# Graph-attention layer with pre-norm, ELU and residual, hand-synchronised over five engines and pipelined across batches

A Trainium2 kernel in raw Bass, reviewed for correctness before it was run.

## The reference

~~~python
import numpy as np
import jax
import jax.numpy as jnp
def _softmax(x, axis=-1):
    return jax.nn.softmax(x, axis=axis)
def _gelu(x):
    return jax.nn.gelu(x, approximate=True)
def _silu(x):
    return jax.nn.silu(x)
def _sigmoid(x):
    return jax.nn.sigmoid(x)
def _layernorm(x, axis=-1, eps=1e-5):
    m = jnp.mean(x, axis=axis, keepdims=True)
    v = jnp.var(x, axis=axis, keepdims=True)
    return (x - m) / jnp.sqrt(v + eps)
def _scatter_add(tgt, idx, src, axis=0):
    return tgt.at[idx].add(src)
def _segment_sum(src, seg, n):
    return jax.ops.segment_sum(src, seg, n)
kernel_name = 'mk_adj_preln_d1_adj_256_011546'
def setup_inputs(seed: int = 0):
    np.random.seed(seed)
    _w = jnp.asarray
    def _rec_inputs():
        import jax
        import jax.numpy as jnp
        _gk = jax.random.key(seed)
        x = -0.0005207 + 1.001 * jax.random.normal(jax.random.fold_in(_gk, 1), (8, 2048, 256), jnp.float32)
        _a = jax.random.bernoulli(jax.random.fold_in(_gk, 2), 0.00195312, (8, 2048, 2048))
        adj = _a.astype(jnp.int32)
        return x, adj
    x, adj = _rec_inputs()
    def _L0_gnn_setup():
        import jax, jax.numpy as jnp
        import numpy as np
        ALPHA = 0.2
        MASK_FILL = -9000000000000000.0
        key = jax.random.key(seed)
        k1, k2, k3, k4 = jax.random.split(key, 4)
        bs, N, fin, fout = (4, 2048, 256, 256)
        h = jax.random.normal(k1, (bs, N, fin), dtype=jnp.float32)
        attn_mask = jax.random.randint(k2, (bs, N, N), 0, 2, dtype=jnp.int32)
        W = jax.random.normal(k3, (fin, fout), dtype=jnp.float32) * 0.0884
        a = jax.random.normal(k4, (2 * fout, 1), dtype=jnp.float32) * 0.105
        return {'h': h, 'attn_mask': attn_mask, 'W': W, 'a': a}
    _L0_gnn_all = _L0_gnn_setup()
    _L0_gnn_in = {k: v for k, v in _L0_gnn_all.items() if k in ('W', 'a', )}
    del _L0_gnn_all
    return {
        "x": x,
        "adj": adj,
        "L0_gnn_W": _L0_gnn_in["W"],
        "L0_gnn_a": _L0_gnn_in["a"],
    }
def reference(x, adj, L0_gnn_W, L0_gnn_a):
    import jax
    import jax.numpy as jnp
    def _L0_gnn_ref(h, attn_mask, W, a):
        import jax, jax.numpy as jnp
        import numpy as np
        ALPHA = 0.2
        MASK_FILL = -9000000000000000.0
        fout = W.shape[1]
        Wh = jnp.einsum('bnf,fo->bno', h, W)
        a1 = a[:fout, 0]
        a2 = a[fout:, 0]
        f1 = Wh @ a1
        f2 = Wh @ a2
        e = f1[:, :, None] + f2[:, None, :]
        e = jnp.where(e >= 0, e, ALPHA * e)
        attention = jnp.where(attn_mask > 0, e, MASK_FILL)
        attention = jax.nn.softmax(attention, axis=1)
        h_prime = jnp.einsum('bij,bjo->bio', attention, Wh)
        return jax.nn.elu(h_prime)
    h = jnp.maximum(_layernorm(x, axis=-1), 0.0)
    x = x + _L0_gnn_ref(h, adj, L0_gnn_W, L0_gnn_a)
    return x
_drawn_inputs = setup_inputs
def setup_inputs(seed=0):
    import zlib
    import numpy as np
    out = dict(_drawn_inputs(seed))
    spreads = {}
    factors = {}
    for name, (base, spread) in spreads.items():
        noise = np.random.default_rng([zlib.crc32(name.encode()), seed]).standard_normal(out[name].shape)
        drawn = base * np.exp(spread * noise) if base else spread * noise
        out[name] = jnp.asarray(drawn.astype(out[name].dtype))
    for name, factor in factors.items():
        out[name] = (out[name] * factor).astype(out[name].dtype)
    return out
~~~

## The kernel

A first version; none has passed the check yet.

The kernel computes layer norm, ReLU, the projection, column-wise masked softmax attention, ELU and the residual for eight graphs of 2048 nodes. Source nodes j sit on partitions so that the softmax over i is a row operation, and the mask is added as 2^56 through tensor-engine transposes. Products are kept near fp32 accuracy by splitting operands into fp16 high and low parts. Half of the outputs accumulate directly in four PSUM banks. The other half is stored and multiplied eight chunks at a time, and projection of the next batch runs fifteen to seventeen chunks ahead.

~~~python
from contextlib import ExitStack
from math import log
import concourse.bass as bass
from concourse import mybir
ALU = mybir.AluOpType
ACT = mybir.ActivationFunctionType
AX_X = mybir.AxisListType.X
F32 = mybir.dt.float32
F16 = mybir.dt.float16
BF16 = mybir.dt.bfloat16
I32 = mybir.dt.int32
ABSMAX = bass.bass_isa.ReduceOp.absmax
P = 128
ALPHA = 0.2
EPS = 1e-5
NOT_AN_EDGE = 2.0 ** 56
P_BITS = 14
W_TOP = 16.0
def graph_attention(nc, x, adj, W, a, out):
    B, N, F = x.shape
    FO = W.shape[1]
    C = N // P
    HALF = N // 2
    NB = HALF // P
    G = C // 2
    KC = F // P
    FW = FO + 2
    R = 4
    assert F == FO == 256 and C == 16 and NB == 8 and G == 8
    with ExitStack() as ctx:
        def sb(name, shape, dt):
            return ctx.enter_context(nc.sbuf_tensor(name, shape, dt))
        def psum(name, shape, dt):
            return ctx.enter_context(nc.psum_tensor(name, shape, dt))
        def sem(name):
            return ctx.enter_context(nc.semaphore(name))
        raw = sb("raw", [P, 2, C, P], I32)
        neg = sb("neg", [P, 2, C, P], BF16)
        f1_row = sb("f1_row", [P, N], F32)
        f1_row_leaky = sb("f1_row_leaky", [P, N], F32)
        prob = sb("prob", [P, 2, N], F32)
        direct = sb("direct", [P, 2, 2, HALF], F16)
        stored = sb("stored", [P, 2, G, 2, HALF], F16)
        wh = sb("wh", [P, C, FO], F32)
        v = sb("v", [P, C, 2, FO], F16)
        part = sb("part", [P, NB, FO], F32)
        z_direct = sb("z_direct", [P, NB, FO], F32)
        z_st = sb("z_st", [P, R, FO], F32)
        elu = sb("elu", [P, R, FO], F32)
        x_in = sb("x_in", [P, 2, F], F32)
        y = sb("y_st", [P, R, FO], F32)
        xn = sb("xn", [P, 2, F], F32)
        h_t = sb("h_t", [P, 2, 2, KC, P], F16)
        f12 = sb("f12", [P, C, 2], F32)
        f1_rest = sb("f1_rest", [P, 2, C], F32)
        f1_cols = sb("f1_cols", [P, 3, C], BF16)
        f1_parts = sb("f1_parts", [3 * C, P], BF16)
        pick = sb("pick", [3 * C, C, P], BF16)
        ident = sb("ident", [P, P], F32)
        ident_b = sb("ident_b", [P, P], BF16)
        w_flat, w_abs, a_flat, a_abs = (prob[:, 0, i * 512:(i + 1) * 512] for i in range(4))
        w_nat = w_flat.rearrange("p (k o) -> p k o", k=KC)
        a_row = a_flat.rearrange("p (s o) -> p s o", s=2)
        w_cat = prob[:, 1, 0:KC * FW].rearrange("p (k o) -> p k o", k=KC)
        w_hi = sb("w_hi", [P, KC, FW], F16)
        w_lo = sb("w_lo", [P, KC, FW], F16)
        tops = sb("tops", [P, 8], F32)
        stats = sb("stats", [P, 2, 6], F32)
        mv = sb("mv", [P, 2, 2], F32)
        var_eps = sb("var_eps", [P, 2], F32)
        rstd = sb("rstd", [P, 2], F32)
        minus_half = sb("minus_half", [P, 1], F32)
        top = sb("top", [P, 2, 2], F32)
        shift = sb("shift", [P, 2], F32)
        total = sb("total", [P, 2], F32)
        inv_total = sb("inv_total", [P, 2], F32)
        acc = psum("acc", [P, NB, FO], F32)
        acc_st = psum("acc_st", [P, 512], F32)
        tp = psum("tp", [P, 2, 512], F32)
        pre = psum("pre", [P, 512], F32)
        tp_b = [tp[:, h, :].bitcast(BF16) for h in range(2)]
        raw_in = [sem(f"raw_in{i}") for i in range(2)]
        x_in_s = [sem(f"x_in_s{i}") for i in range(2)]
        x_res_in = [sem(f"x_res_in{i}") for i in range(R)]
        y_out = [sem(f"y_out{i}") for i in range(R)]
        w_in = sem("w_in")
        ident_0 = sem("ident_0")
        ident_f = sem("ident_f")
        ident_ready = sem("ident_ready")
        pick_ready = sem("pick_ready")
        const_ready = sem("const_ready")
        set_v = sem("set_v")
        w_max = sem("w_max")
        w_max_all = sem("w_max_all")
        w_ready = sem("w_ready")
        neg_ready = sem("neg_ready")
        tp_ready = sem("tp_ready")
        half_ready = sem("half_ready")
        row_scores = sem("row_scores")
        shift_ready = sem("shift_ready")
        prob_ready = sem("prob_ready")
        hi_direct = sem("hi_direct")
        hi_stored = sem("hi_stored")
        lo_direct = sem("lo_direct")
        lo_stored = sem("lo_stored")
        inv_ready = sem("inv_ready")
        v_hi = sem("v_hi")
        v_ready = sem("v_ready")
        direct_done = sem("direct_done")
        stored_done = sem("stored_done")
        part_ready = sem("part_ready")
        z_stored = sem("z_stored")
        z_direct_ready = sem("z_direct_ready")
        z_neg_ready = sem("z_neg_ready")
        z_exp = sem("z_exp")
        elu_ready = sem("elu_ready")
        y_ready = sem("y_ready")
        stats_s = sem("stats_s")
        mv_s = sem("mv_s")
        var_s = sem("var_s")
        rstd_s = sem("rstd_s")
        xn_ready = sem("xn_ready")
        xt_ready = sem("xt_ready")
        ht_hi = sem("ht_hi")
        ht_ready = sem("ht_ready")
        wh_ps = sem("wh_ps")
        f_ready = sem("f_ready")
        wh_ready = sem("wh_ready")
        f1_chain = sem("f1_chain")
        f1_tp = sem("f1_tp")
        f1_parts_ready = sem("f1_parts_ready")
        f1_piece = sem("f1_piece")
        f1_row_ready = sem("f1_row_ready")
        f1_scaled = sem("f1_scaled")
        passed_dve = sem("passed_dve")
        passed_pool = sem("passed_pool")
        passed_pe = sem("passed_pe")
        passed_sp = sem("passed_sp")
        k_out = tops[:, 5:6]
        k_f = tops[:, 6:7]
        LAST = B * C - 1
        def walk(eng, step):
            for j in range(-1, C):
                step(-1, j, -C + j)
            for j in range(C - 1):
                step(0, j, j)
            with eng.Fori(1, B - 1) as b:
                for j in range(-1, C - 1):
                    step(b, j, C + j)
            for j in range(-1, C):
                step(B - 1, j, LAST + 1 - C + j)
            for j in range(C):
                step(B, j, LAST + 1 + j)
        def chunk(s):
            return 0 <= s <= LAST
        def wait(eng, sem, count):
            if not isinstance(count, int) or count > 0:
                eng.wait_ge(sem, count)
        BEGUN = {**{q + 1: [q] for q in range(7)}, 8: [7, 8], 9: [9, 10], 10: [11], 11: [12], 12: [13], 13: [14, 15]}
        def begun(j, s):
            return BEGUN.get(j, []) if s >= C else []
        def output_rows(b, i):
            r = (NB + i if i < NB else i - NB) * P
            return b - 1, slice(r, r + P)
        def h_prime(i):
            return z_st[:, i % R, :] if i < NB else z_direct[:, i - NB, :]
        block = ctx.enter_context(nc.Block())
        @block.sync
        def _(sp):
            sp.dma_start(w_nat, W.rearrange("(k p) o -> p k o", p=P)).then_inc(w_in, 16)
            sp.dma_start(a_flat,
                         a.rearrange("o one -> one o").to_broadcast([P, 2 * FO])).then_inc(w_in, 16)
            def step(b, j, s):
                t = C * b + j
                if chunk(s + 17):
                    wait(sp, xn_ready, t + 16)
                    c = j + 17
                    sp.dma_start(x_in[:, c % 2, :], x[b + c // C, c % C * P:(c % C + 1) * P, :]
                                 ).then_inc(x_in_s[c % 2], 16)
                if chunk(s + 2):
                    wait(sp, neg_ready, t + 1)
                    c = j + 2
                    sp.dma_start(raw[:, c % 2], adj[b + c // C].rearrange("(c p) j -> p c j", p=P)[
                        :, :, c % C * P:(c % C + 1) * P]).then_inc(raw_in[c % 2], 16)
                for i in begun(j, s):
                    wait(sp, y_out[i % R], 16 * (R * (b - 1) + i // R))
                    sp.sem_inc(passed_sp, 1)
                    bo, rows = output_rows(b, i)
                    sp.dma_start(y[:, i % R, :], x[bo, rows, :]).then_inc(x_res_in[i % R], 16)
                for i in begun(j - 1, s):
                    sp.wait_ge(y_ready, C * (b - 1) + i + 1)
                    bo, rows = output_rows(b, i)
                    sp.dma_start(out[bo, rows, :], y[:, i % R, :]).then_inc(y_out[i % R], 16)
            walk(sp, step)
            for i in range(R):
                sp.wait_ge(y_out[i], 16 * R * B)
        @block.tensor
        def _(pe):
            def step(b, j, s):
                t = C * b + j
                if chunk(s + 15):
                    pe.wait_ge(ht_ready, t + 16)
                    if s == -15:
                        pe.wait_ge(w_ready, 1)
                    h = h_t[:, (j + 15) % 2]
                    terms = [(h_hilo, w, k) for h_hilo, w in ((0, w_hi), (0, w_lo), (1, w_hi)) for k in range(KC)]
                    for m, (part_h, w, k) in enumerate(terms):
                        last = nc.tensor.matmul(pre[:, 0:FW], h[:, part_h, k, :], w[:, k, :],
                                                start=(m == 0), stop=(m == len(terms) - 1))
                    last.then_inc(wh_ps, 1)
                if j == 0 and chunk(s):
                    pe.wait_ge(f1_chain, 5 * (b + 1))
                    wait(pe, half_ready, 2 * t)
                    if s == 0:
                        pe.wait_ge(pick_ready, 1)
                    pe.wait_ge(ident_ready, 1)
                    pe.sem_inc(passed_pe, 1)
                    nc.tensor.transpose(tp_b[0][0:3 * C, 0:P], f1_cols[:].rearrange("p s c -> p (s c)"),
                                        ident_b[:]).then_inc(f1_tp, 1)
                    pe.wait_ge(f1_parts_ready, b + 1)
                    for piece in range(4):
                        if piece >= 2:
                            pe.wait_ge(f1_scaled, 4 * b + piece - 1)
                        for m in range(4):
                            last = nc.tensor.matmul(tp[:, piece % 2, m * P:(m + 1) * P], pick[:, 4 * piece + m, :],
                                                    f1_parts[:], start=True, stop=True)
                        last.then_inc(f1_piece, 1)
                if chunk(s):
                    pe.wait_ge(neg_ready, t + 1)
                    if s == 0:
                        pe.wait_ge(ident_ready, 1)
                    for h in range(2):
                        wait(pe, half_ready, 2 * (t - 1) + h + 1)
                        if j == 0:
                            pe.wait_ge(f1_scaled, 4 * b + 3 + h)
                        for m in range(NB):
                            last = nc.tensor.transpose(tp_b[h][:, m * P:(m + 1) * P], neg[:, j % 2, h * NB + m, :],
                                                       ident_b[:])
                        last.then_inc(tp_ready, 1)
                if G <= s - 1 <= LAST + G:
                    ju = (j - 1) % C
                    q = ju % G
                    group = (ju // G + 1) % 2
                    pe.wait_ge(lo_stored, t - 1 - q)
                    if s - 1 > G:
                        if 1 <= ju <= G:
                            pe.wait_ge(z_stored, G * (b + (j - 1) // C - 1) + ju)
                        elif ju == 0:
                            pe.wait_ge(part_ready, G * (b + (j - 1) // C))
                        else:
                            pe.wait_ge(part_ready, G * (b + (j - 1) // C) + ju - G)
                    for c in range(G):
                        p_st = stored[:, group, c]
                        v_c = v[:, group * G + c]
                        rows = slice(q * P, (q + 1) * P)
                        nc.tensor.matmul(acc_st[:, 0:FO], p_st[:, 0, rows], v_c[:, 0, :], start=(c == 0), stop=False)
                        nc.tensor.matmul(acc_st[:, 0:FO], p_st[:, 0, rows], v_c[:, 1, :], start=False, stop=False)
                        last = nc.tensor.matmul(acc_st[:, 0:FO], p_st[:, 1, rows], v_c[:, 0, :], start=False,
                                                stop=(c == G - 1))
                    last.then_inc(stored_done, 1)
                if chunk(s + 16):
                    pe.wait_ge(xn_ready, t + 17)
                    wait(pe, wh_ready, t + 16)
                    if s == -16:
                        pe.wait_ge(ident_f, 1)
                    for k in range(KC):
                        last = nc.tensor.transpose(pre[:, k * P:(k + 1) * P], xn[:, j % 2, k * P:(k + 1) * P], ident[:])
                    last.then_inc(xt_ready, 1)
                if chunk(s - 1):
                    ju = (j - 1) % C
                    pe.wait_ge(lo_direct, t)
                    pe.wait_ge(v_ready, t)
                    if ju == 0:
                        wait(pe, z_direct_ready, b + (j - 1) // C)
                    p_d = direct[:, ju % 2]
                    for m in range(NB):
                        rows = slice(m * P, (m + 1) * P)
                        nc.tensor.matmul(acc[:, m, :], p_d[:, 0, rows], v[:, ju, 0, :],
                                         start=(ju == 0 and m % 2 == 0), stop=False, skip_group_check=True)
                        nc.tensor.matmul(acc[:, m, :], p_d[:, 0, rows], v[:, ju, 1, :],
                                         start=False, stop=False, skip_group_check=True)
                        last = nc.tensor.matmul(acc[:, m, :], p_d[:, 1, rows], v[:, ju, 0, :],
                                                start=False, stop=(ju == C - 1), skip_group_check=True)
                    last.then_inc(direct_done, 1)
            walk(pe, step)
        @block.scalar
        def _(act):
            def step(b, j, s):
                t = C * b + j
                if j == 0 and chunk(s):
                    for piece in range(4):
                        cols = slice(piece * 512, (piece + 1) * 512)
                        act.wait_ge(f1_piece, 4 * b + piece + 1)
                        nc.scalar.copy(f1_row[:, cols], tp[:, piece % 2, :]).then_inc(f1_row_ready, 1)
                        nc.scalar.mul(f1_row_leaky[:, cols], tp[:, piece % 2, :], ALPHA).then_inc(f1_scaled, 1)
                if chunk(s):
                    act.wait_ge(half_ready, 2 * t + 2)
                    act.wait_ge(shift_ready, t + 1)
                    wait(act, inv_ready, t - 1)
                    nc.scalar.activation(prob[:, j % 2, :], prob[:, j % 2, :], ACT.Exp, scale=-1.0,
                                         bias=shift[:, j % 2:j % 2 + 1],
                                         accum_out=total[:, j % 2:j % 2 + 1]).then_inc(prob_ready, 1)
                if chunk(s):
                    act.wait_ge(prob_ready, t + 1)
                    wait(act, direct_done, t - 1)
                    nc.scalar.copy(direct[:, j % 2, 0, :], prob[:, j % 2, 0:HALF]).then_inc(hi_direct, 1)
                    if j % G == 0:
                        wait(act, stored_done, t - G)
                    nc.scalar.copy(stored[:, j % C // G, j % G, 0, :], prob[:, j % 2, HALF:N]).then_inc(hi_stored, 1)
                if chunk(s + 15):
                    act.wait_ge(wh_ps, t + 16)
                    act.wait_ge(f_ready, t + 16)
                    wait(act, v_ready, t)
                    nc.scalar.activation(wh[:, (j + 15) % C, :], pre[:, 0:FO], ACT.Copy, scale=2.0 ** P_BITS
                                         ).then_inc(wh_ready, 1)
                if j == 1 and s >= C:
                    act.wait_ge(direct_done, C * b)
                    wait(act, elu_ready, C * (b - 1))
                    nc.scalar.activation(z_direct[:].rearrange("p m o -> p (m o)"), acc[:].rearrange("p m o -> p (m o)"),
                                         ACT.Copy, scale=k_out).then_inc(z_direct_ready, 1)
                if chunk(s + 16):
                    act.wait_ge(xt_ready, t + 17)
                    wait(act, wh_ps, t + 15)
                    nc.scalar.activation(h_t[:, j % 2, 0].rearrange("p k c -> p (k c)"), pre[:, 0:F], ACT.Relu
                                         ).then_inc(ht_hi, 1)
                if chunk(s - 1) and s - 1 >= G and (j - 1) % C >= G:
                    act.wait_ge(stored_done, t - G)
                    nc.scalar.activation(part[:, (j - 1) % G, :], acc_st[:, 0:FO], ACT.Copy, scale=k_out
                                         ).then_inc(part_ready, 1)
                for i in begun(j - 1, s):
                    act.wait_ge(z_neg_ready, C * (b - 1) + i + 1)
                    nc.scalar.activation(elu[:, i % R, :], elu[:, i % R, :], ACT.Exp).then_inc(z_exp, 1)
            walk(act, step)
        @block.vector
        def _(dve):
            links = [0]
            def link(ins):
                links[0] += 1
                ins.then_inc(set_v, 1)
                dve.wait_ge(set_v, links[0])
            dve.wait_ge(w_in, 32)
            nc.vector.scalar_tensor_tensor(out=w_abs, in0=w_flat, scalar=-1.0, in1=w_flat, op0=ALU.mult,
                                           op1=ALU.max)
            link(nc.vector.scalar_tensor_tensor(out=a_abs, in0=a_flat, scalar=-1.0, in1=a_flat, op0=ALU.mult,
                                                op1=ALU.max))
            nc.vector.reduce_max(tops[:, 0:1], w_abs, AX_X).then_inc(w_max, 1)
            link(nc.vector.reduce_max(tops[:, 1:2], a_abs, AX_X))
            dve.wait_ge(w_max_all, 1)
            link(nc.vector.tensor_scalar(tops[:, 2:3], tops[:, 1:2], 1e-30, None, ALU.max))
            link(nc.vector.tensor_scalar(tops[:, 3:4], tops[:, 7:8], 1e-30, None, ALU.max))
            link(nc.vector.reciprocal(tops[:, 0:2], tops[:, 2:4]))
            link(nc.vector.tensor_scalar(tops[:, 4:5], tops[:, 1:2], W_TOP, None, ALU.mult))
            link(nc.vector.tensor_scalar(tops[:, 5:6], tops[:, 3:4], 2.0 ** -P_BITS / W_TOP, None, ALU.mult))
            link(nc.vector.tensor_scalar(tops[:, 6:7], tops[:, 3:4], tops[:, 2:3], None, ALU.mult))
            link(nc.vector.tensor_scalar(tops[:, 6:7], tops[:, 6:7], -1.0 / W_TOP, None, ALU.mult))
            link(nc.vector.tensor_scalar(a_flat, a_flat, tops[:, 0:1], None, ALU.mult))
            link(nc.vector.tensor_scalar(w_cat[:, :, 0:FO], w_nat, tops[:, 4:5], None, ALU.mult))
            for k in range(KC):
                for side in range(2):
                    link(nc.vector.tensor_tensor(w_abs[:, 0:FO], w_cat[:, k, 0:FO], a_row[:, side, :], ALU.mult))
                    link(nc.vector.reduce_sum(w_cat[:, k, FO + side:FO + side + 1], w_abs[:, 0:FO], AX_X))
            link(nc.vector.tensor_scalar(w_cat[:, :, FO + 1:FW], w_cat[:, :, FO + 1:FW], 1.0 - ALPHA, None, ALU.mult))
            link(nc.vector.tensor_copy(w_hi[:], w_cat))
            nc.vector.tensor_tensor(w_lo[:], w_cat, w_hi[:], ALU.subtract).then_inc(w_ready, 1)
            def step(b, j, s):
                t = C * b + j
                def take_f():
                    dve.wait_ge(wh_ps, t + 16)
                    nc.vector.tensor_scalar(f12[:, (j + 15) % C, :], pre[:, FO:FW], k_f, None, ALU.mult
                                            ).then_inc(f_ready, 1)
                if j == 0 and chunk(s):
                    take_f()
                    dve.wait_ge(f_ready, t + 16)
                    f1 = f12[:, :, 0]
                    nc.vector.tensor_copy(f1_cols[:, 0, :], f1).then_inc(f1_chain, 1)
                    dve.wait_ge(f1_chain, 5 * b + 1)
                    nc.vector.tensor_tensor(f1_rest[:, 0, :], f1, f1_cols[:, 0, :], ALU.subtract).then_inc(f1_chain, 1)
                    dve.wait_ge(f1_chain, 5 * b + 2)
                    nc.vector.tensor_copy(f1_cols[:, 1, :], f1_rest[:, 0, :]).then_inc(f1_chain, 1)
                    dve.wait_ge(f1_chain, 5 * b + 3)
                    nc.vector.tensor_tensor(f1_rest[:, 1, :], f1_rest[:, 0, :], f1_cols[:, 1, :], ALU.subtract
                                            ).then_inc(f1_chain, 1)
                    dve.wait_ge(f1_chain, 5 * b + 4)
                    nc.vector.tensor_copy(f1_cols[:, 2, :], f1_rest[:, 1, :]).then_inc(f1_chain, 1)
                    dve.wait_ge(f1_tp, b + 1)
                    nc.vector.tensor_copy(f1_parts[:], tp_b[0][0:3 * C, 0:P]).then_inc(f1_parts_ready, 1)
                if chunk(s):
                    if j == 0:
                        dve.wait_ge(f1_scaled, 4 * (b + 1))
                    wait(dve, lo_stored, t - 1)
                    nc.vector.scalar_tensor_tensor(out=prob[:, j % 2, :], in0=f1_row[:], scalar=f12[:, j % C, 1:2],
                                                   in1=f1_row_leaky[:], op0=ALU.add, op1=ALU.min
                                                   ).then_inc(row_scores, 1)
                    dve.wait_ge(row_scores, t + 1)
                    for h in range(2):
                        half = slice(h * HALF, (h + 1) * HALF)
                        dve.wait_ge(tp_ready, 2 * t + h + 1)
                        dve.sem_inc(passed_dve, 1)
                        nc.vector.tensor_tensor_reduce(
                            out=prob[:, j % 2, half], in0=tp_b[h], in1=prob[:, j % 2, half], scale=1.0, scalar=3.0e38,
                            op0=ALU.add, op1=ALU.min, accum_out=top[:, j % 2, h:h + 1]).then_inc(half_ready, 1)
                    dve.wait_ge(half_ready, 2 * t + 2)
                    nc.vector.tensor_scalar(shift[:, j % 2:j % 2 + 1], top[:, j % 2, 0:1], top[:, j % 2, 1:2],
                                            P_BITS * log(2.0), ALU.min, ALU.add).then_inc(shift_ready, 1)
                if chunk(s + 15) and j != 0:
                    take_f()
                if chunk(s - 1):
                    ju = (j - 1) % C
                    p = prob[:, ju % 2, :]
                    dve.wait_ge(hi_direct, t)
                    wait(dve, direct_done, t - 2)
                    nc.vector.tensor_tensor(direct[:, ju % 2, 1, :], p[:, 0:HALF], direct[:, ju % 2, 0, :],
                                            ALU.subtract).then_inc(lo_direct, 1)
                    nc.vector.reciprocal(inv_total[:, ju % 2:ju % 2 + 1], total[:, ju % 2:ju % 2 + 1]
                                         ).then_inc(inv_ready, 1)
                    dve.wait_ge(inv_ready, t)
                    dve.wait_ge(wh_ready, t)
                    if ju % G == 0:
                        wait(dve, stored_done, t - 1 - G)
                    inv = inv_total[:, ju % 2:ju % 2 + 1]
                    nc.vector.tensor_scalar(v[:, ju, 0, :], wh[:, ju, :], inv, None, ALU.mult).then_inc(v_hi, 1)
                    dve.wait_ge(v_hi, t)
                    nc.vector.scalar_tensor_tensor(out=v[:, ju, 1, :], in0=wh[:, ju, :], scalar=inv,
                                                   in1=v[:, ju, 0, :], op0=ALU.mult, op1=ALU.subtract
                                                   ).then_inc(v_ready, 1)
                c = j + 17
                if chunk(s + 17):
                    dve.wait_ge(x_in_s[c % 2], 16 * (C // 2 * b + c // 2 + 1))
                    wait(dve, rstd_s, t + 16)
                    nc.vector.bn_stats(stats[:, c % 2, :], x_in[:, c % 2, :]).then_inc(stats_s, 1)
                    dve.wait_ge(stats_s, t + 18)
                    dve.sem_inc(passed_dve, 1)
                    nc.vector.bn_aggr(mv[:, c % 2, :], stats[:, c % 2, :]).then_inc(mv_s, 1)
                    dve.wait_ge(mv_s, t + 18)
                    nc.vector.tensor_scalar(var_eps[:, c % 2:c % 2 + 1], mv[:, c % 2, 1:2], EPS, None, ALU.add
                                            ).then_inc(var_s, 1)
                if chunk(s + 1):
                    j1 = j + 1
                    dve.wait_ge(raw_in[j1 % 2], 16 * (C // 2 * b + j1 // 2 + 1))
                    wait(dve, tp_ready, 2 * t)
                    nc.vector.tensor_scalar(neg[:, j1 % 2], raw[:, j1 % 2], 0.0, NOT_AN_EDGE, ALU.is_le, ALU.mult
                                            ).then_inc(neg_ready, 1)
                if chunk(s + 17):
                    dve.wait_ge(rstd_s, t + 18)
                    wait(dve, xt_ready, t + 16)
                    nc.vector.tensor_scalar(xn[:, c % 2, :], x_in[:, c % 2, :], mv[:, c % 2, 0:1],
                                            rstd[:, c % 2:c % 2 + 1], ALU.subtract, ALU.mult).then_inc(xn_ready, 1)
                for i in begun(j, s):
                    if i < NB:
                        dve.wait_ge(stored_done, t - G)
                        dve.wait_ge(part_ready, G * (b - 1) + i + 1)
                        nc.vector.scalar_tensor_tensor(out=z_st[:, i % R, :], in0=acc_st[:, 0:FO], scalar=k_out,
                                                       in1=part[:, i, :], op0=ALU.mult, op1=ALU.add
                                                       ).then_inc(z_stored, 1)
                for i in begun(j - 1, s):
                    dve.wait_ge(z_exp, C * (b - 1) + i + 1)
                    nc.vector.scalar_tensor_tensor(out=elu[:, i % R, :], in0=elu[:, i % R, :], scalar=-1.0,
                                                   in1=h_prime(i), op0=ALU.add, op1=ALU.max).then_inc(elu_ready, 1)
                if chunk(s + 16):
                    dve.wait_ge(ht_hi, t + 17)
                    nc.vector.scalar_tensor_tensor(out=h_t[:, j % 2, 1].rearrange("p k c -> p (k c)"), in0=pre[:, 0:F],
                                                   scalar=0.0, in1=h_t[:, j % 2, 0].rearrange("p k c -> p (k c)"),
                                                   op0=ALU.max, op1=ALU.subtract).then_inc(ht_ready, 1)
            walk(dve, step)
        @block.gpsimd
        def _(pool):
            nc.gpsimd.memset(ident[:], 0.0).then_inc(ident_0, 1)
            nc.gpsimd.memset(pick[:], 0.0).then_inc(ident_0, 1)
            nc.gpsimd.memset(minus_half[:], -0.5).then_inc(const_ready, 1)
            pool.wait_ge(ident_0, 2)
            nc.gpsimd.affine_select(out=ident[:], in_=ident[:], compare_op=ALU.not_equal, fill=1.0, base=0,
                                    pattern=[[-1, P]], channel_multiplier=1).then_inc(ident_f, 1)
            for third in range(3):
                pool.wait_ge(ident_0, 2 + third)
                last = nc.gpsimd.affine_select(out=pick[:], in_=pick[:], compare_op=ALU.not_equal, fill=1.0,
                                               base=-C * third, pattern=[[-1, C], [0, P]], channel_multiplier=1)
                last.then_inc(ident_0 if third < 2 else pick_ready, 1)
            pool.wait_ge(ident_f, 1)
            nc.gpsimd.tensor_copy(ident_b[:], ident[:]).then_inc(ident_ready, 1)
            pool.wait_ge(w_max, 1)
            nc.gpsimd.partition_all_reduce(tops[:, 7:8], tops[:, 0:1], P, ABSMAX).then_inc(w_max_all, 1)
            pool.wait_ge(const_ready, 1)
            def step(b, j, s):
                t = C * b + j
                c = j + 17
                if chunk(s + 17):
                    pool.wait_ge(var_s, t + 18)
                    wait(pool, xn_ready, t + 16)
                    nc.gpsimd.tensor_tensor(rstd[:, c % 2:c % 2 + 1], var_eps[:, c % 2:c % 2 + 1], minus_half[:],
                                            ALU.pow).then_inc(rstd_s, 1)
                if chunk(s):
                    st = stored[:, j % C // G, j % G]
                    pool.wait_ge(hi_stored, t + 1)
                    nc.gpsimd.tensor_tensor(st[:, 1, :], prob[:, j % 2, HALF:N], st[:, 0, :], ALU.subtract
                                            ).then_inc(lo_stored, 1)
                for i in begun(j, s):
                    wait(pool, y_ready, C * (b - 1) + max(i - R + 1, 0))
                    if i < NB:
                        pool.wait_ge(z_stored, G * (b - 1) + i + 1)
                    else:
                        pool.wait_ge(z_direct_ready, b)
                    pool.sem_inc(passed_pool, 1)
                    nc.gpsimd.tensor_scalar(elu[:, i % R, :], h_prime(i), 0.0, -3.0e38, ALU.min, ALU.max
                                            ).then_inc(z_neg_ready, 1)
                for i in begun(j - 1, s):
                    pool.wait_ge(elu_ready, C * (b - 1) + i + 1)
                    pool.wait_ge(x_res_in[i % R], 16 * (R * (b - 1) + i // R + 1))
                    nc.gpsimd.tensor_tensor(y[:, i % R, :], y[:, i % R, :], elu[:, i % R, :], ALU.add
                                            ).then_inc(y_ready, 1)
            walk(pool, step)
def kernel(x, adj, L0_gnn_W, L0_gnn_a):
    import numpy as np
    import concourse.bacc as bacc
    from concourse.bass_utils import run_bass_kernel_spmd
    nc = bacc.Bacc("TRN2", target_bir_lowering=False, num_devices=1)
    arrays, args = {}, []
    for name, value in (("x", x), ("adj", adj), ("W", L0_gnn_W), ("a", L0_gnn_a)):
        value = np.ascontiguousarray(value)
        arrays[f"in_{name}"] = value
        args.append(nc.dram_tensor(f"in_{name}", value.shape, mybir.dt.from_np(value.dtype), kind="ExternalInput").ap())
    y = nc.dram_tensor("out", args[0].shape, F32, kind="ExternalOutput").ap()
    graph_attention(nc, *args, y)
    result = run_bass_kernel_spmd(nc, [arrays], core_ids=[0])
    return result.results[0]["out"]
~~~

## The check

The check is the build for the chip, then a run in the instruction-level simulator with its race detector on. The run must end, and the outputs must be finite and agree with the reference within bounds. The ways it can end:

A. it passes
B. a data race: two accesses to the same memory (SBUF, PSUM or DRAM) that nothing orders, a PSUM bank conflict among them
C. a semaphore race: a wait that different increments can meet, or an increment or clear that is not ordered with a wait and can change what the wait sees
D. deadlock or hang: instructions wait on each other for ever, whether the build finds the cycle, the simulator stops, or the run times out
E. NaN or inf turns up in an output or on the way
F. wrong values: finite, but they differ from the reference by more than the check allows
G. a read of memory that was never written or still holds another tile's data, or an access out of bounds
H. the build refuses the kernel: no space, an operand or instruction that the hardware rules do not allow, or a check of the builder such as low-precision accumulation
I. the chip stops the program with an error

## The review, before the run

Below, t is the chunk index of a step, and each step of `walk` advances it by one.

**Walk.** The static parts cover s=-17..14, the loop (b=1..6) s=15..110, and the tail s=111..143. The loop tests conditions on s=15..30. The furthest prefetch, s+17, reaches exactly 127 at s=110, so no guard differs between loop trips.

**Bank `pre`.**
- The projection waits `ht_ready, t + 16`, after both h_t readers.
- The scalar engine waits `f_ready` before its copy, so its read never meets `take_f`.
- The transposes wait `wh_ready, t + 16`.
- The low-half read waits `ht_hi`. Every access is serial.

**Banks `tp`.**
- Mask transposes wait `half_ready, 2 * (t - 1) + h + 1`.
- At j=0 the f1 transpose waits `half_ready, 2 * t`. Pieces 2 and 3 wait `4 * b + piece - 1`. Mask halves wait `4 * b + 3 + h`.

**Bank `acc_st`.** Product number s-1-G makes `stored_done` equal t-G.
- For ju 1..8 the previous reader is `z_stored` at G(b-1)+ju.
- For ju=0 it is `part_ready` at Gb. For ju 9..15 it is `part_ready` with ju-G.
- At j=-1, b=1 the count is 6, and six parts exist by then.

**Banks `acc`.** `start=(ju == 0 and m % 2 == 0)` clears a bank once, and the odd m overwrites through cleared bits. The Trainium skill, "PSUM — Partial Sum Buffer", gives this idiom for disjoint columns. Chunk 16b waits `z_direct_ready` ≥ b.

**SBUF reuse.**
- `prob`: `lo_stored, t - 1` covers chunk t-2. The high copies and exp precede it.
- `stored`: at j%G==0 the wait t-G is the product of the same step, which the tensor engine issues before anything that needs this copy.
- `v`: t-1-G gives 16b at ju=8, the last product reading slots 8..15, and 16b-8 at ju=0. Both are right.
- `wh`: `v_ready, t`. `direct`: t-1 and t-2. `total`: `inv_ready, t - 1`.
- `elu`: `i - R + 1` is the add four outputs back. `BEGUN` puts that add in an earlier step, and the tightest are i=10 and i=11, whose i=6 and i=7 adds are at j=8 and j=9.
- `z_direct`: `elu_ready` ≥ C(b-1).
- The weights borrow `prob`. Its later score writes come after the vector engine's `set_v` waits and after its wait on `wh_ps`, whose matmuls waited for `w_ready`.

**DMA semaphores.** Each slot has its own, with one transfer in flight. Only `w_in` holds two, and it is waited for at 32. Each `y_out` ends at 4·8·16=512, which is `16 * R * B`.

**Deadlock.** Within a step, the projection precedes the f1 work, scores, exp and copies. These lead to `v`, `wh`, the xn transposes, `h_t` and elu. Remaining waits name an earlier step. The second-half stages never wait on a later part of their own step, so no cycle was found.

**Same-engine reads after writes.** Chains such as `set_v`, `f1_chain`, `row_scores`, `prob_ready`, `v_hi` and `inv_ready` cover them. Setup relies on in-order completion only for the first `w_abs` write.

**Numerics.**
- min(-f1-0.8f2, -0.2f1) is the negated leaky score without its i-independent term.
- A column without edges gives exp(0)=1 everywhere, which is uniform as in the reference.
- p peaks at 2^14, inside fp16. v is at most a few thousand.
- Three bf16 parts carry f1. `k_out` undoes 16·2^14.
- Upper rows go to i<8, matching `output_rows`.

**Uninitialised reads.** The f1 copy reads only the 48×128 region written. `pick` is cleared first.

**Space.** SBUF comes to about 206,400 bytes per partition, against the roughly 208 KiB in the Trainium skill, "SBUF — State Buffer". PSUM uses all eight banks exactly.

**Least trust.** The builder's acceptance of unusual operations deserves the least trust: `ALU.pow` in a GpSimd `tensor_tensor`, `tensor_tensor_reduce` with min and an in-place output, `partition_all_reduce`, and many register-valued waits in one unrolled loop body. The SBUF margin is only about 6 KB. The `passed_*` increments are never waited on and are harmless.

Chances: A 0.60, B 0.07, C 0.04, D 0.05, E 0.03, F 0.06, G 0.03, H 0.11, I 0.01.

Forecast: A.

## The result

The version passed the check.

## Why

The version passed, so the build, the race detector and the value comparison all accepted it. No earlier try or run with a part left out is shown. The reasons below come from reading the code, and every broken variant named is not run.

**Pipeline offset.** Projection runs 15 chunks ahead. At j=0 `take_f()` writes slot `(j + 15) % C` = 15, so `f12` holds all 16 chunks of the batch when the f1 chain reads it. At j=1 the same line overwrites slot 0, which the score of j=0 has already used. An offset of 16 would replace slot 0 before that score, and one of 14 would leave slot 15 stale.

**Shared accumulator banks.** For even m, outputs m and m+1 share a bank of `acc`. The flag `start=(ju == 0 and m % 2 == 0)` clears the bank's bits once, and the odd output then overwrites through cleared bits. This is the disjoint-column idiom of the Trainium skill, "PSUM — Partial Sum Buffer". With start on every m, the odd output would clear the even one's bits, and chunk 1 would then overwrite chunk 0's sum.

**One bank for two products.** `acc_st` serves both groups in turn. The product with ju=8 waits `z_stored` at 8(b-1)+8, the add for q=7, which the vector engine issues at j=8. The product with ju=0 waits `part_ready` at 8b. A count one lower would let the tensor engine write while the last reader still reads.

**Values v under the stored products.** These products wait `lo_stored` and never `v_ready` in their own block. Program order covers them. The product with ju=8 sits in step j=9, and at j=8 the tensor engine already passed `pe.wait_ge(v_ready, t)` with t=16b+8. Overwriting is held by `wait(dve, stored_done, t - 1 - G)`, which gives 16b-8 at ju=0 and 16b at ju=8.

**Output ring.** Pool waits on its own `y_ready` before reusing an `elu` slot, and its add stands in the second loop, `begun(j - 1, s)`. Output 10 begins at j=9, and the add of output 6 is at j=8, so it is already behind. Listing output 10 at j=8 would put the wait in front of the add it needs on the same engine, and Pool would stop.

**Transfers.** Each slot of `raw` and `x_in` has its own load semaphore, and each slot of `y` has one for loads and one for stores, each with one transfer in flight. `w_in` carries two transfers, but the only wait is at 32, the full sum.

**Numbers.** A non-edge score becomes exactly 2^56, because the score is far below half the spacing of fp32 there. In a column without edges the shift also rounds to 2^56, the exponent is 0, and all weights are equal, as in the reference. Otherwise the largest weight is about 2^14, inside fp16, and that factor goes out with `inv_total`. `k_out` removes W_TOP and the separate 2^14 put on `wh`, and restores the largest weight of W. High and low halves keep the fp16 products close to fp32.

**Not settled.** One pass does not show how close the outputs came to the bound. The purpose of the `passed_*` increments is not shown either, since nothing waits on them. The run does not say which waits could be dropped.

## On a chip

It also leaves open orderings that rest on one engine finishing in order, such as `f1_scaled` standing for the earlier `f1_row` copy. The second rests on the code; no chip run is shown.

## The review in hindsight

The forecast was right. What decided it was putting numbers into several reuse counts, for example "t-1-G gives 16b at ju=8, the last product reading slots 8..15, and 16b-8 at ju=0", and checking that the loop's guards do not change between trips.

Two steps were thinner than they read. The review covered the overwriting of `v` but not the first use by the stored products, which have no `v_ready` wait of their own. The earlier wait in the tensor engine's preceding step closes that.

"Remaining waits name an earlier step" is also too broad. The adds into `z_st` and the copies into `part` wait `stored_done` at t-G, which is the product of the same step. This is safe because that product's own waits name low halves and drains of earlier steps, and what stands before it in the tensor engine's program needs neither that add nor that copy. The review's next sentence points that way without showing it.

The place it trusted least, the builder's acceptance of unusual operations and the narrow SBUF margin, could not be closed from the code alone. The run closed it. The 11 percent left on a build refusal was reasonable.

## What to carry to other kernels

In a hand-synchronised pipeline, write each wait as a count of finished chunks and substitute the first, last and wrap-around index. Do this for first use as well as for reuse, since a consumer may be covered only by a wait its engine passed a step earlier. Where an engine waits on its own semaphore, check that the increment stands before the wait in its program. When two accumulation groups are open at once in a PSUM bank, let only the first matmul issued there in each round carry the start flag, check that it writes every 32-partition quadrant the groups use, and keep their columns disjoint.
